# A change to a kernel

A Trainium2 kernel in raw Bass. Each change is traced through the code before it is run; then its result is given, and at the end why.

## The inputs

From the reference program:

~~~python
kernel_name = 'mk_decoder_preln_d1_seqx_r8_d7a0a1'
~~~

The reference program's inputs, by name, type and shape:

~~~text
x: float32 [8, 128, 512]
ctx_4096: float32 [8, 128, 512]
mask_BxSxS2_bk0: bool [8, 128, 128]
L0_attn_A_log: float32 [512, 16]
L0_attn_D: float32 [512]
L0_attn_x_proj_w: float32 [48, 512]
L0_attn_dt_proj_w: float32 [512, 16]
L0_attn_dt_proj_b: float32 [512]
L0_xattn_position_bias: float32 [32, 128, 128]
L0_xattn_ln_weight: float32 [512]
L0_xattn_w_q: float32 [4096, 512]
L0_xattn_w_k: float32 [4096, 512]
L0_xattn_w_v: float32 [4096, 512]
L0_xattn_w_out: float32 [512, 4096]
L0_ffn_W: float32 [512, 512]
L0_ffn_b: float32 [512]
L0_ffn_A: float32 [16, 16, 512]
L0_ffn_B: float32 [16, 512, 16]
L0_ffn_probs: float32 [16]
~~~

## The kernel

This version passes the check below. Parts that the changes do not touch are left out, as marked.

~~~python
from contextlib import ExitStack
import concourse.bass as bass
from concourse import mybir
F32 = mybir.dt.float32
F32R = mybir.dt.float32r
BF16 = mybir.dt.bfloat16
U8 = mybir.dt.uint8
ALU = mybir.AluOpType
ACT = mybir.ActivationFunctionType
AX_X = mybir.AxisListType.X
P = 128
B = 8
S = 128
D = 512
C = D // P
T = B * S
H = 32
N = 16
R = 16
RX = R + 2 * N
G = 4
NG = H // G
HB = B // 2
HT = HB * S
KP = 2 * G
SUMS = KP + B
STEPS = 2 * H
TRI = 3
NSTEP = 2 * N
E = 16
ER = E * 16 // P
WARM = 40
ENTRY = 4
KZ = 12
Y_AT = KP
EARLY = 11
EPS = 1e-5
MASKED = -1e30
def slot(g, j):
    more = 0
    if g >= 1:
        more += min(j + 1, HB) if g == 1 and j < HB else HB + 1
        more += 0 if g == 1 and j < KP else min(j - KP + 1, C) if g == 1 else C
    if g >= 5:
        more += min(j + 1, HB) if g == 5 else HB
    if g >= 7 or g == 6 and j >= KP:
        more += min(j - KP + 1, C) if g == 6 else C
    return SUMS * g + j + more
XT = [slot(1, b) - 1 for b in range(HB)]
XP = slot(1, HB) - 1
DT = [slot(1, KP + c) - 1 for c in range(C)]
YT = [slot(5, b) - 1 for b in range(HB)]
ZT = [slot(6, KP + c) - 1 for c in range(C)]
LOOP_GROUPS = (2, 5)
HOOKS = (24, 26)
T_SUM, T_TR, T_XP, T_DT, T_EXP = 273, 45, 340, 85, 234
def due(s):
    single = {**{t: T_TR for t in XT + YT + ZT}, **{t: T_DT for t in DT}, XP: T_XP}
    e = EARLY + sum(single.get(t, T_SUM) for t in range(XT[0] + 1, s)) // T_EXP
    return min(C * NSTEP, e - sum(e > C * k for k in HOOKS))
EXP_AT = DT[-1] + 2
LOG_AT = next(s for s in range(slot(1, 0), slot(NG, 0)) if due(s) >= 11 * C - 2)
def split_slot(m):
    return slot(m // 2, 2) if m % 2 else slot(m // 2 - 1, KP + 2)
def decoder_layer(nc, a):
    k_dram = nc.dram_tensor("k_scratch", (STEPS, P, HT), F32, kind="Internal").ap()
    v_dram = nc.dram_tensor("v_scratch", (STEPS, P, HT), F32, kind="Internal").ap()
    xp_dram = nc.dram_tensor("xp_scratch", (2, 2, N, HT), F32, kind="Internal").ap()
    v_dram_g = v_dram.rearrange("(q h) p x -> q p h x", h=G)
    with ExitStack() as whole:
        def sb(stack, name, shape, dt=F32, side="left"):
            return stack.enter_context(nc.sbuf_tensor(name, shape, dt, side=side))
        pair = range(2)
        acc = whole.enter_context(nc.psum_tensor("acc", [P, 4, 512], F32))
        misc = whole.enter_context(nc.psum_tensor("misc", [P, 4, 512], F32))
        psT, psO, psQ, psS = (acc[:, i, :] for i in range(4))
        four = [psQ, psS, psT, psO]
        b_ps = [acc[:, 2], acc[:, 3]]
        h_ps = misc[:, :, :].rearrange("p c t -> p (c t)")
        base = sb(whole, "base", [P, B, D])
        ident = sb(whole, "ident", [P, P])
        maskadd = sb(whole, "maskadd", [P, B, S], BF16)
        anykey = sb(whole, "anykey", [P, B])
        lnw = sb(whole, "lnw", [P, C])
        stats = sb(whole, "stats", [P, B, 6])
        mv = sb(whole, "mv", [P, B, 2])
        var = sb(whole, "var", [P, 2, B])
        rstd = sb(whole, "rstd", [P, 2, B])
        mix = sb(whole, "mix", [P, 2, B])
        minus_half = sb(whole, "minus_half", [P, 2, B])
        with ExitStack() as first:
            xpw = sb(first, "xpw", [P, C, RX])
            dtw = sb(first, "dtw", [R, D])
            maskraw = sb(first, "maskraw", [P, B, S], U8)
            rest = sb(first, "rest", [P, C, HT])
        with ExitStack() as heads:
            wq_raw = [sb(heads, f"wq_raw{i}", [P, C, P]) for i in pair]
            wq_hi = [sb(heads, f"wq_hi{i}", [P, C, P], F32R) for i in pair]
            wq_lo = [sb(heads, f"wq_lo{i}", [P, C, P], F32R) for i in pair]
        sb(whole, "early_end", [P, 6, C * P])
        with ExitStack() as scan:
            dt_ = sb(scan, "dt_", [P, 2, C, HB, S])
            u = sb(scan, "u", [P, 2, C, HB, S])
            w = sb(scan, "w", [P, 2, C, HB, S])
            dA = [sb(scan, f"dA{i}", [P, C, HB, S]) for i in pair]
            bc = [sb(scan, f"bc{i}", [P, 2, HT]) for i in range(TRI)]
            y = sb(scan, "y", [P, B, C, S])
            negA = sb(scan, "negA", [P, C, N])
            dskip = sb(scan, "dskip", [P, C])
            dtb = sb(scan, "dtb", [P, C])
# ... lines 111 to 142 left out
        wo_hi = [sb(whole, f"wo_hi{i}", [P, D], F32R, "right") for i in pair]
        wo_lo = [sb(whole, f"wo_lo{i}", [P, D], F32R, "right") for i in pair]
        q_sb = [sb(whole, f"q_sb{i}", [P, HT], F32, "right") for i in pair]
        weff_hi = sb(whole, "weff_hi", [P, C, D], F32R, "right")
        weff_lo = sb(whole, "weff_lo", [P, C, D], F32R, "right")
        sb(whole, "st_end", [P, 6, HT], F32, "right")
        zf_hi = sb(whole, "zf_hi", [P, C, T], F32R, "right")
        zf_lo = sb(whole, "zf_lo", [P, C, T], F32R, "right")
        y_tok = y[:, :, :, :].rearrange("p b c s -> p b (c s)")
        def y_half(half):
            return y[:, half * HB:(half + 1) * HB].rearrange("p b c s -> p c b s")
        z_raw = u[:, :, :, :, :].rearrange("p h c b s -> p h c (b s)")
        xp_sb = base[:, 0:2, :]
        ctx_raw = base[:, :, :].rearrange("p (c h) t -> p c (h t)", c=C)
        def sem(name):
            return whole.enter_context(nc.semaphore(name))
        x_in = [sem(f"x_in{i}") for i in range(2)]
        ctx_in = [sem(f"ctx_in{i}") for i in range(C)]
        params_in, wraw_in = sem("params_in"), sem("wraw_in")
        x_again = [sem(f"x_again{i}") for i in range(2)]
        k_stored = [sem(f"k_stored{i}") for i in range(2)]
        v_stored = [sem(f"v_stored{i}") for i in range(2)]
        xp_stored = sem("xp_stored")
        bc_in = [sem(f"bc_in{i}") for i in range(TRI)]
        wq_in = [sem(f"wq_in{i}") for i in pair]
        wo_in = [sem(f"wo_in{i}") for i in pair]
        kb_in = [sem(f"kb_in{i}") for i in pair]
        v_in = [sem(f"v_in{i}") for i in pair]
        ffn_in, out_stored = sem("ffn_in"), sem("out_stored")
        ident_set, ident_done, mask_done = sem("ident_set"), sem("ident_done"), sem("mask_done")
        ctx_hi_done, ctx_lo_done = sem("ctx_hi_done"), sem("ctx_lo_done")
        wk_hi_0, wk_lo_0 = sem("wk_hi_0"), sem("wk_lo_0")
        w_hi_done, w_lo_done = sem("w_hi_done"), sem("w_lo_done")
        sum_done, sum_evac = sem("sum_done"), sem("sum_evac")
        ln_stats, ln_var, ln_root, half_set = sem("ln_stats"), sem("ln_var"), sem("ln_root"), sem("half_set")
        ln_neg, mix_ready, base_mixed = sem("ln_neg"), sem("mix_ready"), sem("base_mixed")
        ln1_done = sem("ln1_done")
        xt_ps, xt_evac, xp_ps, xp_evac, dt_ps = sem("xt_ps"), sem("xt_evac"), sem("xp_ps"), sem("xp_evac"), sem("dt_ps")
        sp_max, sp_abs, sp_exp = sem("sp_max"), sem("sp_abs"), sem("sp_exp")
        sp_log, sp_rest, sp_done, u_done = sem("sp_log"), sem("sp_rest"), sem("sp_done"), sem("u_done")
        a_exp, a_neg, sp_one = sem("a_exp"), sem("a_neg"), sem("sp_one")
        y_ready, da_free, da_ready = sem("y_ready"), sem("da_free"), sem("da_ready")
        y0_done, b_ready = sem("y0_done"), sem("b_ready")
        dbx_done, prod_done = sem("dbx_done"), sem("prod_done")
        yt_ps, yt_evac, x1_done, zn_done = sem("yt_ps"), sem("yt_evac"), sem("x1_done"), sem("zn_done")
        zt_ps, z_evac = sem("zt_ps"), sem("z_evac")
        z_hi_done, z_lo_done = sem("z_hi_done"), sem("z_lo_done")
        wq_hi_done, wq_lo_done = sem("wq_hi_done"), sem("wq_lo_done")
        wo_hi_done, wo_lo_done = sem("wo_hi_done"), sem("wo_lo_done")
        q_done, q_evac, s_done, sb_done = sem("q_done"), sem("q_evac"), sem("s_done"), sem("sb_done")
# ... lines 193 to 216 left out
        def known(g):
            return isinstance(g, int)
        def runs(g):
            return not known(g) or 0 <= g < STEPS
        def in_count(g, p, n):
            return n * (g // 2 + 1) if known(g) else n // 2 * (g - p) + n
        def slot_of(g, j):
            return slot(g, j) if known(g) else SUMS * g + j + slot(LOOP_GROUPS[0], 0) - SUMS * LOOP_GROUPS[0]
        @block.sync
        def _(sp):
            for c in range(C):
                sp.dma_start(wraw[:, c], a["wk"][0][:, c]).then_inc(ctx_in[c], 16)
                sp.dma_start(ctx_raw[:, c], a["ctxT"][:, c]).then_inc(ctx_in[c], 16)
            for i in range(2):
                sp.dma_start(y_tok[:, HB * i:HB * (i + 1)],
                             a["x"][HB * i:HB * (i + 1)].rearrange("b t d -> t b d")).then_inc(x_in[i], 16)
                if i == 0:
                    for dst, src in ((negA, "A_log"), (dskip, "D"), (dtb, "dt_b"), (xpw, "xp_w"), (dtw, "dt_w"), (lnw, "ln_w")):
                        sp.dma_start(dst[:], a[src]).then_inc(params_in, 16)
            sp.dma_start(maskraw[:], a["mask"].rearrange("b q k -> q b k")).then_inc(params_in, 16)
            def k_store(g, j):
                sp.wait_ge(sum_evac, slot_of(g, j) + 1)
                sp.dma_start(k_dram[H * (j % 2) + G * g + j // 2], kst[j % 2][:]).then_inc(k_stored[j % 2], 16)
            def v_store(g, q):
                sp.wait_ge(sum_evac, slot_of(g, KP + 2 * q + 1) + 1)
                sp.dma_start(v_dram_g[NG * (q // 2) + g, :, :, 2 * P * (q % 2):2 * P * (q % 2 + 1)],
                             vst[q % 2][:, :, :, :].rearrange("p h b d -> p h (b d)")).then_inc(v_stored[q % 2], 16)
            def load_w(w_of_group, c):
                sp.dma_start(wraw[:, c], w_of_group[:, c]).then_inc(wraw_in, 16)
            def load_x(b):
                sp.dma_start(base[:, b], a["x"][b]).then_inc(x_again[b // HB], 16)
            def k_group(g, at=5, x_half=None):
                for j in range(KP):
                    k_store(g, j)
                    if x_half is not None and j < HB:
                        load_x(x_half * HB + j)
                    if j == at and not (known(g) and g == NG - 1):
                        sp.wait_ge(w_lo_done, 2 * g + 1)
                        for c in range(C):
                            load_w(a["wk"][g + 1], c)
            def v_group(g, at=2):
                for q in range(4):
                    v_store(g, q)
                    if q == at:
                        sp.wait_ge(w_lo_done, 2 * g + 2)
                        for c in range(C):
                            load_w(a["wv"][g + 1], c)
# ... lines 264 to 273 left out
            def load_wq(h, p):
                sp.dma_start(wq_raw[p][:], a["wq"][h]).then_inc(wq_in[p], 16)
            def load_kb(g, h, p):
                sp.dma_start(k_sb[p][:], k_dram[g]).then_inc(kb_in[p], 16)
                sp.dma_start(bias[p][:], a["pbias"][h]).then_inc(kb_in[p], 16)
            sp.wait_ge(sp_done, 2)
            for g in range(2):
                load_wq(g, g)
            sp.wait_ge(sum_evac, DT[-1] + 1)
            sp.wait_ge(xp_stored, 32)
            for g in range(5, NG - 1):
# ... lines 285 to 292 left out
            sp.wait_ge(w_lo_done, 2 * NG - 1)
            sp.wait_ge(y_ready, NSTEP - 1)
            load_kb(0, 0, 0)
            def head(g, half):
                return g % H if known(g) else g - H * half
            def step(g, par, half):
# ... lines 299 to 313 left out
                if known(g) and g == H - 2:
                    sp.wait_ge(y_ready, NSTEP - 1 + HB)
                    sp.dma_start(ffn_w[:], a["ffn_w"]).then_inc(ffn_in, 16)
                    sp.dma_start(ea_sb[:], a["ffn_a"]).then_inc(ffn_in, 16)
# ... lines 318 to 321 left out
            def behind(g):
                if g in (0, 2):
                    v_store(NG - 1, 2 + g // 2)
                if g == 3:
                    for i in range(2):
                        sp.wait_ge(v_stored[i], 16 * 2 * NG)
            pipeline(sp, step, behind)
            for b in range(B):
                sp.wait_ge(out_ready, b + 1)
                sp.dma_start(a["out"][b], base[:, b]).then_inc(out_stored, 16)
            sp.wait_ge(out_stored, 16 * B)
        @block.tensor
        def _(pe):
            def three(out, w_hi, w_lo, m_hi, m_lo, first, last):
                pe.matmul(out, w_hi, m_hi, start=first, stop=False)
                pe.matmul(out, w_hi, m_lo, start=False, stop=False)
                return pe.matmul(out, w_lo, m_hi, start=False, stop=last)
            def bank_of(s):
                return s if s < 4 else s % 2
            def wait_bank(g, j):
                if known(g) and slot(g, j) < 6:
                    pe.wait_ge(sum_evac, slot(g, j) - 3)
                else:
                    pe.wait_ge(sum_evac, slot_of(g, j) - 1)
            def parity(g, j):
                return slot(g if known(g) else LOOP_GROUPS[0], j) % 2
            def k_sum(g, j):
                wait_bank(g, j)
                hd, half = slice(j // 2 * P, (j // 2 + 1) * P), slice(j % 2 * HT, (j % 2 + 1) * HT)
                for c in range(C):
                    mm = three(acc[:, parity(g, j)], wk_hi[:, c, hd], wk_lo[:, c, hd], ctx_hi[:, c, half], ctx_lo[:, c, half],
                               c == 0, c == C - 1)
                mm.then_inc(sum_done, 1)
            def v_sum(g, b):
                wait_bank(g, KP + b)
                tok = slice(b * S, (b + 1) * S)
                for c in range(C):
                    mm = three(acc[:, parity(g, KP + b)], ctx_hi[:, c, tok], ctx_lo[:, c, tok], wv_hi[:, c], wv_lo[:, c],
                               c == 0, c == C - 1)
                mm.then_inc(sum_done, 1)
# ... lines 362 to 364 left out
            for c in range(C):
# ... lines 366 to 370 left out
                for j in range(4):
                    w_part, m_part = slice(j // 2 * P, (j // 2 + 1) * P), slice(j % 2 * HT, (j % 2 + 1) * HT)
                    pe.matmul(acc[:, j], wk_lo[:, c, w_part], ctx_hi[:, c, m_part], start=False, stop=False)
                pe.wait_ge(ctx_lo_done, c + 1)
                for j in range(4):
                    w_part, m_part = slice(j // 2 * P, (j // 2 + 1) * P), slice(j % 2 * HT, (j % 2 + 1) * HT)
                    mm = pe.matmul(acc[:, j], wk_hi[:, c, w_part], ctx_lo[:, c, m_part], start=False, stop=(c == C - 1))
                    if c == C - 1:
                        mm.then_inc(sum_done, 1)
            def x_transpose(b, out):
                pe.wait_ge(ln1_done, b + 1)
                for c in range(C):
                    mm = pe.transpose(out[:, c * S:(c + 1) * S], y_tok[:, b, c * P:(c + 1) * P], ident[:])
                return mm
            def x_proj(half, out):
                for c in range(C):
                    mm = pe.matmul(out[0:RX], xpw[:, c], y[:, half * HB:(half + 1) * HB, c, :], start=(c == 0), stop=(c == C - 1))
                return mm
            def dt_proj(half, c, out):
                return pe.matmul(out, dtw[:, c * P:(c + 1) * P], xp_sb[0:R, half], start=True, stop=True)
            k_sum(0, 4)
            for b in range(HB):
                x_transpose(b, misc[:, b]).then_inc(xt_ps, 1)
            k_sum(0, 5)
            pe.wait_ge(params_in, 16 * 7)
            pe.wait_ge(xt_evac, HB)
            x_proj(0, misc[:, 0]).then_inc(xp_ps, 1)
            k_sum(0, 6)
            pe.wait_ge(xp_evac, 1)
            for c in range(C):
                dt_proj(0, c, misc[:, c]).then_inc(dt_ps, 1)
            k_sum(0, 7)
            def k_group(g, js=range(KP)):
                pe.wait_ge(w_lo_done, 2 * g)
                for j in js:
                    k_sum(g, j)
            def v_group(g, bs=range(B)):
                pe.wait_ge(w_lo_done, 2 * g + 1)
                for b in bs:
                    v_sum(g, b)
            v_group(0)
            pe.wait_ge(w_lo_done, 2)
            for b in range(HB):
                pe.wait_ge(sum_evac, XT[b] - 1)
                x_transpose(HB + b, acc[:, XT[b] % 2]).then_inc(sum_done, 1)
                k_sum(1, b)
            pe.wait_ge(sum_evac, XP - 1)
            x_proj(1, acc[:, XP % 2]).then_inc(sum_done, 1)
            k_group(1, range(HB, KP))
            pe.wait_ge(w_lo_done, 3)
            for c in range(C):
                pe.wait_ge(sum_evac, max(DT[c] - 1, XP + 1))
                dt_proj(1, c, acc[:, DT[c] % 2]).then_inc(sum_done, 1)
                v_sum(1, c)
            v_group(1, range(C, B))
            with pe.Fori(*LOOP_GROUPS) as g:
                k_group(g)
                v_group(g)
            def y_transpose(b, out):
                for c in range(C):
                    mm = pe.transpose(out[:, c * P:(c + 1) * P], y[:, b, c], ident[:])
                return mm
            def z_transpose(half, c, out):
                for b in range(HB):
                    if c == 0:
                        pe.wait_ge(zn_done, half * HB + b + 1)
                    mm = pe.transpose(out[:, b * S:(b + 1) * S], y_tok[:, half * HB + b, c * P:(c + 1) * P], ident[:])
                return mm
            pe.wait_ge(y_ready, N)
            pe.wait_ge(w_lo_done, 2 * 5)
            for b in range(HB):
                pe.wait_ge(sum_evac, YT[b] - 1)
                y_transpose(b, acc[:, YT[b] % 2]).then_inc(sum_done, 1)
                k_sum(5, b)
# ... lines 445 to 448 left out
            for c in range(C):
                pe.wait_ge(sum_evac, ZT[c] - 1)
                z_transpose(0, c, acc[:, ZT[c] % 2]).then_inc(sum_done, 1)
                v_sum(6, c)
            v_group(6, range(C, B))
            k_group(NG - 1)
            for b in range(HB):
                pe.wait_ge(y_ready, NSTEP + b)
                y_transpose(HB + b, misc[:, b]).then_inc(yt_ps, 1)
            v_group(NG - 1, range(KZ - KP))
# ... lines 459 to 462 left out
            def weff_sum_of(c):
                if c == 0:
                    pe.wait_ge(eb_done, ER)
                    pe.wait_ge(q_evac, STEPS)
                else:
                    pe.wait_ge(weff_sum, c)
                for e in range(ER):
                    mm = pe.matmul(psQ, ea_sb[:, e, c * P:(c + 1) * P], eb_sb[:, e], start=(e == 0), stop=(e == ER - 1))
                mm.then_inc(weff_ps, 1)
            def f_input(half, *free):
                for c in range(C):
                    pe.wait_ge(*free[c])
                    out = misc[:, c] if half else four[c]
                    for b in range(HB):
                        if c == 0:
                            pe.wait_ge(ln3_done, half * HB + b + 1)
                        mm = pe.transpose(out[:, b * S:(b + 1) * S], xn[:, half * HB + b, c * P:(c + 1) * P], ident[:])
                    mm.then_inc(zf_ps, 1)
# ... lines 481 to 544 left out
            def behind(g):
                if g == 0:
                    v_sum(NG - 1, KZ - KP)
                    v_sum(NG - 1, KZ - KP + 1)
                if g == 1:
                    v_sum(NG - 1, B - 2)
                if g == 2:
                    pe.wait_ge(pt_evac, 1)
                    v_sum(NG - 1, B - 1)
# ... lines 554 to 570 left out
        def _(act):
            def of_half(half):
                return slice(half * HB, (half + 1) * HB)
            def split_w(m, hi):
                act.wait_ge(wraw_in, 16 * C * m)
                act.activation(hi[:], wraw[:], ACT.Copy).then_inc(w_hi_done, 1)
            def bank(s):
                act.wait_ge(sum_done, s + 1)
                return acc[:, s if s < 4 else s % 2]
            def k_copy(g, j):
                if g or j >= 2:
                    act.wait_ge(k_stored[j % 2], 16 * (KP // 2 * g + j // 2))
                act.activation(kst[j % 2][:], bank(slot(g, j)), ACT.Copy).then_inc(sum_evac, 1)
            def v_copy(g, b):
                q = b // 2
                if g or q >= 2:
                    act.wait_ge(v_stored[q % 2], 16 * (2 * g + q // 2))
                act.activation(vst[q % 2][:, :, b % 2], bank(slot(g, KP + b)).rearrange("p (h d) -> p h d", d=P),
                               ACT.Copy).then_inc(sum_evac, 1)
            def xt_copy(b):
                act.wait_ge(xt_ps, b + 1)
                act.activation(y_tok[:, b], misc[:, b], ACT.Copy).then_inc(xt_evac, 1)
            def xp_store(half):
                act.dma_start(xp_dram[half].rearrange("a n t -> (a n) t"), xp_sb[R:RX, half]).then_inc(xp_stored, 16)
            def dA_exp(k, c):
                half, n = k // N, k % N
                if n == 0 and c == 0:
                    act.wait_ge(sp_done, half + 1)
                act.wait_ge(da_free, k + 1)
                act.activation(dA[k % 2][:, c, :, 1:S], dt_[:, half, c, :, 1:S],
                               ACT.Exp, scale=negA[:, c, n:n + 1]).then_inc(da_ready, 1)
            def load_bc(k):
                if k >= TRI:
                    act.wait_ge(prod_done, k - TRI + 1)
                    act.wait_ge(b_ready, k - TRI + 1)
                act.wait_ge(xp_stored, 16 * (k // N + 1))
                act.dma_start(bc[k % TRI][:], xp_dram[k // N, :, k % N].partition_broadcast(P)).then_inc(bc_in[k % TRI], 16)
            def b_copy(k):
                act.wait_ge(bc_in[k % TRI], 16 * (k // TRI + 1))
                if k >= 2:
                    act.wait_ge(dbx_done, k - 1)
                act.activation(b_ps[k % 2], bc[k % TRI][:, 0], ACT.Copy).then_inc(b_ready, 1)
            def softplus_1(kind, part):
                e = u[:, 1, 2 * part:2 * part + 2]
                if kind == "exp":
                    act.wait_ge(sum_evac, DT[-1] + 1)
                    act.activation(e, e, ACT.Exp, scale=-1.0).then_inc(sp_exp, 1)
                else:
                    act.wait_ge(sp_rest, 3)
                    act.activation(e, e, ACT.Ln, bias=1.0).then_inc(sp_log, 1)
            def y0_copy(half, cs):
                act.wait_ge(u_done, half + 1)
                for c in cs:
                    act.activation(y[:, of_half(half), c], y[:, of_half(half), c], ACT.Copy,
                                   scale=dskip[:, c:c + 1]).then_inc(y0_done, 1)
            def exps(done, upto):
                for e in range(done, upto):
                    k, c = e // C, e % C
                    dA_exp(k, c)
                    if c == 1 and TRI - 1 <= k < NSTEP - 1:
                        load_bc(k + 1)
                    if c == 0 and k:
                        b_copy(k)
                    if c == C - 1:
                        if k == 15:
                            y0_copy(1, range(C))
                return max(done, upto)
            act.wait_ge(ident_done, 1)
            act.activation(anykey[:, 0:1], ident[:, 0:1], ACT.Exp)
            for c in range(C):
                act.wait_ge(ctx_in[c], 32)
                act.activation(wk_hi[:, c], wraw[:, c], ACT.Copy).then_inc(wk_hi_0, 1)
                act.activation(ctx_hi[:, c], ctx_raw[:, c], ACT.Copy).then_inc(ctx_hi_done, 1)
            for j in range(5):
                k_copy(0, j)
            for b in range(HB):
                xt_copy(b)
            split_w(1, wv_hi)
            act.wait_ge(params_in, 16 * 7)
            act.activation(negA[:], negA[:], ACT.Exp).then_inc(a_exp, 1)
            act.wait_ge(a_exp, 1)
            act.activation(negA[:], negA[:], ACT.Copy, scale=-1.0).then_inc(a_neg, 1)
            k_copy(0, 5)
            act.wait_ge(xp_ps, 1)
            act.activation(xp_sb[0:RX, 0], misc[0:RX, 0], ACT.Copy).then_inc(xp_evac, 1)
            act.wait_ge(xp_evac, 1)
            xp_store(0)
            k_copy(0, 6)
            for k in range(TRI):
                load_bc(k)
            for part in range(2):
                cs = slice(2 * part, 2 * part + 2)
                for c in range(2 * part, 2 * part + 2):
                    act.wait_ge(sp_max, c + 1)
                    act.activation(w[:, 0, c], misc[:, c], ACT.Abs, bias=dtb[:, c:c + 1]).then_inc(sp_abs, 1)
                act.wait_ge(sp_abs, 2 * part + 2)
                act.activation(w[:, 0, cs], w[:, 0, cs], ACT.Exp, scale=-1.0).then_inc(sp_exp, 1)
# ... lines 668 to 672 left out
            act.activation(mix[:, 0, 0:1], negA[:, 0, 0:1], ACT.Exp)
            act.wait_ge(sum_evac, 4)
            b_copy(0)
            act.wait_ge(a_neg, 1)
# ... lines 677 to 679 left out
            v_copy(0, 3)
            y0_copy(0, range(2))
            v_copy(0, 4)
            y0_copy(0, range(2, C))
            emitted = exps(emitted, C + 2)
            v_copy(0, 5)
            emitted = exps(emitted, 2 * C)
            v_copy(0, 6)
            v_copy(0, 7)
            def xt_slot(b):
                act.activation(y_tok[:, HB + b], bank(XT[b]), ACT.Copy).then_inc(sum_evac, 1)
            def xp_slot():
                act.activation(xp_sb[0:RX, 1], bank(XP)[0:RX], ACT.Copy).then_inc(sum_evac, 1)
                act.wait_ge(sum_evac, XP + 1)
                xp_store(1)
            def dt_slot(c):
                r = bank(DT[c]).rearrange("p (b s) -> p b s", s=S)
                act.activation(dt_[:, 1, c], r, ACT.Relu, bias=dtb[:, c:c + 1])
                act.activation(u[:, 1, c], r, ACT.Abs, bias=dtb[:, c:c + 1]).then_inc(sum_evac, 1)
            def yt_slot(b):
                act.activation(y_tok[:, b], bank(YT[b]), ACT.Copy).then_inc(sum_evac, 1)
            def new_base_0(b):
                act.wait_ge(zn_done, b + 1)
                act.wait_ge(mix_ready, 1)
                act.activation(base[:, b], base[:, b], ACT.Identity, scale=mix[:, 1, b:b + 1], bias=mix[:, 0, b:b + 1]).then_inc(base_mixed, 1)
            def z_slot(c):
                act.activation(z_raw[:, 0, c], bank(ZT[c]), ACT.Copy, scale=lnw[:, c:c + 1]).then_inc(sum_evac, 1)
            def z_high(half, cs):
                act.activation(z_hi[:, half, cs], z_raw[:, half, cs], ACT.Copy).then_inc(z_hi_done, 1)
            def split_wq(g, p):
                act.wait_ge(wq_in[p], in_count(g, p, 16))
                if not known(g) or g > 1:
                    act.wait_ge(q_done, g - 1)
                act.activation(wq_hi[p][:], wq_raw[p][:], ACT.Copy).then_inc(wq_hi_done, 1)
            for g in range(1, NG):
                for j in range(SUMS if g < NG - 1 else KZ):
# ... lines 716 to 726 left out
                    if g == 6 and j == KP + C:
                        act.wait_ge(sum_evac, ZT[-1] + 1)
                        z_high(0, slice(0, C))
                    if g == NG - 1 and 3 <= j < 3 + HB:
                        new_base_0(j - 3)
                    if g == NG - 1 and j == Y_AT:
                        for b in range(HB):
                            act.wait_ge(yt_ps, b + 1)
                            act.activation(y_tok[:, HB + b], misc[:, b], ACT.Copy).then_inc(yt_evac, 1)
                    if g == NG - 1 and j == KP:
                        split_wq(0, 0)
# ... lines 738 to 752 left out
            for c in range(C):
                act.wait_ge(zt_ps, c + 1)
                act.activation(z_raw[:, 1, c], misc[:, c], ACT.Copy, scale=lnw[:, c:c + 1]).then_inc(z_evac, 1)
            def split_wo(g, p):
                act.wait_ge(wo_in[p], in_count(g, p, 16))
                if not known(g) or g > 1:
                    act.wait_ge(o_done, g - 1)
                act.activation(wo_hi[p][:], wo_raw[p][:], ACT.Copy).then_inc(wo_hi_done, 1)
            def step(g, par, half):
                p = par % 2
                if runs(g):
                    act.wait_ge(q_done, g + 1)
                    if not known(g) or g > 1:
                        act.wait_ge(s_done, g - 1)
                    act.activation(q_sb[p][:], psQ, ACT.Copy).then_inc(q_evac, 1)
                if runs(g) and runs(g + 1):
                    split_wq(g + 1, 1 - p)
# ... lines 770 to 780 left out
                if runs(g - 2):
                    act.wait_ge(pv_done, g - 1)
                    if not known(g) or g > 3:
                        act.wait_ge(o_done, g - 3)
                    act.activation(ot_hi[p][:], psO, ACT.Copy).then_inc(ot_hi_done, 1)
                if known(g) and g == STEPS:
                    high_weff(range(2))
            def high_weff(cs):
                for c in cs:
                    act.wait_ge(weff_sum, c + 1)
                    act.activation(weff_hi[:, c], ffn_w[:, c], ACT.Copy).then_inc(weff_hi_done, 1)
            def behind(g):
                if g == 0:
                    for j in range(KZ, KZ + 2):
                        v_copy(NG - 1, j - KP)
                    act.wait_ge(z_evac, C)
                    z_high(1, slice(0, C))
                if g == 1:
                    v_copy(NG - 1, B - 2)
                if g == 2:
                    v_copy(NG - 1, B - 1)
            pipeline(act, step, behind)
            high_weff(range(3, C))
            for half in range(2):
                for c in range(C):
                    act.wait_ge(zf_ps, C * half + c + 1)
                    act.activation(zf_hi[:, c, half * HT:(half + 1) * HT], misc[:, c] if half else four[c],
                                   ACT.Copy).then_inc(zf_hi_done, 1)
        @block.vector
        def _(dve):
            links = [0]
            def link(ins):
                links[0] += 1
                ins.then_inc(dve_chain, 1)
                dve.wait_ge(dve_chain, links[0])
            def of_half(half):
                return slice(half * HB, (half + 1) * HB)
            def moments(tile, half):
                bs = range(half * HB, (half + 1) * HB)
                for b in bs:
                    last = dve.bn_stats(stats[:, b], tile[:, b])
                link(last)
                for b in bs:
                    last = dve.bn_aggr(mv[:, b], stats[:, b])
                last.then_inc(ln_stats, 1)
            def norm(out, tile, b, kind=0):
                return dve.tensor_scalar(out, tile, mv[:, b, 0:1], rstd[:, kind, b:b + 1], ALU.subtract, ALU.mult)
            for c in range(C):
                dve.wait_ge(ctx_hi_done, c + 1)
                dve.tensor_tensor(ctx_lo[:, c], ctx_raw[:, c], ctx_hi[:, c].bitcast(F32), ALU.subtract).then_inc(ctx_lo_done, 1)
            def ln1_moments(half):
                dve.wait_ge(x_in[half], 16)
                moments(y_tok, half)
            def ln1_norm(half):
                dve.wait_ge(ln_root, half + 1)
                for b in range(half * HB, (half + 1) * HB):
                    norm(y_tok[:, b], y_tok[:, b], b).then_inc(ln1_done, 1)
            ln1_moments(0)
            ln1_norm(0)
            ln1_moments(1)
            dve.wait_ge(params_in, 16 * 7)
            dve.tensor_scalar(maskadd[:], maskraw[:], 1.0, -MASKED, ALU.subtract, ALU.mult).then_inc(mask_done, 1)
            dve.tensor_reduce(anykey[:], maskraw[:], AX_X, ALU.max).then_inc(mask_done, 1)
            for i in pair:
                dve.memset(dA[i][:, :, :, 0:1], 0.0).then_inc(da_free, 1)
            ln1_norm(1)
            for c in range(C):
                dve.wait_ge(dt_ps, c + 1)
                dve.tensor_scalar(dt_[:, 0, c], misc[:, c].rearrange("p (b s) -> p b s", s=S),
                                  dtb[:, c:c + 1], 0.0, ALU.add, ALU.max).then_inc(sp_max, 1)
            def flat(t):
                return t.rearrange("p c b s -> p (c b s)")
            rest_f = rest[:, :, :].rearrange("p c t -> p (c t)")
            for part in range(2):
                e, r = flat(w[:, 0, 2 * part:2 * part + 2]), rest_f[:, part * 2 * HT:(part + 1) * 2 * HT]
                dve.wait_ge(sp_exp, part + 1)
                link(dve.tensor_scalar(r, e, 1.0, -1.0, ALU.add, ALU.add))
                dve.tensor_tensor(r, e, r, ALU.subtract).then_inc(sp_rest, 1)
            dve.wait_ge(sp_rest, 2)
            dve.wait_ge(sp_max, C)
# ... lines 861 to 865 left out
            def every(t):
                return t.unsqueeze(1).to_broadcast([P, C, HT])
            def cols(t):
                return t.rearrange("p c b s -> p c (b s)")
            def dbx(k):
                half, n = k // N, k % N
                dve.wait_ge(b_ready, k + 1)
                if n == 0:
                    dve.wait_ge(u_done, half + 1)
                if k:
                    dve.wait_ge(prod_done, k)
                dve.tensor_tensor(misc[:, :, :], cols(u[:, half]), every(b_ps[k % 2]), ALU.mult).then_inc(dbx_done, 1)
            def scan_step(k):
                dve.wait_ge(da_ready, C * (k + 1))
                dve.wait_ge(dbx_done, k + 1)
                dve.tensor_tensor_scan(h_ps, flat(dA[k % 2][:, :, :, :]), h_ps, 0.0, ALU.mult, ALU.add).then_inc(da_free, 1)
            def times_c(k):
                dve.wait_ge(bc_in[k % TRI], 16 * (k // TRI + 1))
                if k >= 2:
                    dve.wait_ge(y_ready, k - 1)
                dve.wait_ge(da_free, k + 3)
                dve.tensor_tensor(cols(w[:, k % 2]), misc[:, :, :], every(bc[k % TRI][:, 1]), ALU.mult).then_inc(prod_done, 1)
            def x1_sum_1():
                dve.wait_ge(x_again[1], 16 * HB)
                dve.wait_ge(yt_evac, HB)
                dve.tensor_tensor(base[:, of_half(1)], base[:, of_half(1)], y_tok[:, of_half(1)], ALU.add).then_inc(x1_done, 1)
            def x1_moments(half):
                dve.wait_ge(x1_done, half + 1)
                moments(base, half)
            def z_norm(half):
                dve.wait_ge(ln_root, 3 + half)
                for b in range(half * HB, (half + 1) * HB):
                    norm(y_tok[:, b], base[:, b], b, 1).then_inc(zn_done, 1)
            def new_base_1():
                dve.wait_ge(zn_done, B)
                dve.wait_ge(mix_ready, 2)
                for b in range(HB, B):
                    last = dve.tensor_scalar(base[:, b], base[:, b], mix[:, 1, b:b + 1], mix[:, 0, b:b + 1], ALU.mult, ALU.add)
                link(last)
            for k in range(NSTEP):
# ... lines 906 to 911 left out
                times_c(k)
            dve.wait_ge(y_ready, NSTEP - 1)
            dve.wait_ge(prod_done, NSTEP)
            for b in range(HB):
                dve.tensor_tensor(y[:, HB + b], y[:, HB + b], w[:, (NSTEP - 1) % 2, :, b], ALU.add).then_inc(y_ready, 1)
            x1_sum_1()
            x1_moments(1)
            z_norm(1)
            new_base_1()
            def step(g, par, half):
# ... lines 922 to 929 left out
                if runs(g - 1):
# ... lines 931 to 936 left out
                    dve.wait_ge(sb_done, g)
                    dve.tensor_reduce(negm[q][:], prob[q][:], AX_X, ALU.max, negate=True).then_inc(mx_done, 1)
                if known(g):
                    if g - 3 == H - 1:
# ... lines 941 to 957 left out
                if runs(g - 2):
                    dve.wait_ge(ot_hi_done, g - 1)
                    dve.tensor_tensor(ot_lo[p][:], psO, ot_hi[p][:].bitcast(F32), ALU.subtract).then_inc(ot_lo_done, 1)
            def add_sums(half):
                dve.wait_ge(o_done, (half + 1) * H)
                if half == 0:
                    dve.wait_ge(base_mixed, HB)
                for b in range(HB):
                    i = half * HB + b
                    dve.scalar_tensor_tensor(base[:, i], misc[:, b], anykey[:, i:i + 1], base[:, i], ALU.mult,
                                             ALU.add).then_inc(x2_done, 1)
            def sum_weff(c):
                dve.wait_ge(weff_ps, c + 1)
                dve.tensor_tensor(ffn_w[:, c], ffn_w[:, c], psQ, ALU.add).then_inc(weff_sum, 1)
            def low_weff(cs):
                for c in cs:
                    dve.wait_ge(weff_hi_done, c + 1)
                    dve.tensor_tensor(weff_lo[:, c], ffn_w[:, c], weff_hi[:, c].bitcast(F32), ALU.subtract).then_inc(weff_lo_done, 1)
            def moments_3(half):
                dve.wait_ge(x2_done, (half + 1) * HB)
                moments(base, half)
            def norm_3(bs):
                if bs[0] % HB == 0:
                    dve.wait_ge(ln_root, 5 + bs[0] // HB)
                for b in bs:
                    norm(xn[:, b], base[:, b], b).then_inc(ln3_done, 1)
            def f_split(half):
                for c in range(C):
                    dve.wait_ge(zf_hi_done, C * half + c + 1)
                    dve.tensor_tensor(zf_lo[:, c, half * HT:(half + 1) * HT], misc[:, c] if half else four[c],
                                      zf_hi[:, c, half * HT:(half + 1) * HT].bitcast(F32), ALU.subtract).then_inc(zf_lo_done, 1)
            def finish(bs):
                for b in bs:
                    dve.wait_ge(bias_added, b + 1)
                    dve.wait_ge(f_done, b + 1)
                    dve.tensor_tensor(base[:, b], base[:, b], four[b % HB], ALU.add).then_inc(out_ready, 1)
            def behind(g):
                if g == 0:
                    dve.wait_ge(z_hi_done, 2)
                    dve.tensor_tensor(z_lo[:, 1], z_raw[:, 1], z_hi[:, 1].bitcast(F32), ALU.subtract).then_inc(z_lo_done, 1)
            pipeline(dve, step, behind)
            low_weff(range(2, C))
            f_split(0)
            add_sums(1)
            moments_3(1)
            norm_3(range(HB, B))
            finish(range(2))
            f_split(1)
            finish(range(2, B))
        @block.gpsimd
        def _(pool):
            pool.memset(ident[:], 0.0).then_inc(ident_set, 1)
            pool.wait_ge(ident_set, 1)
            pool.affine_select(out=ident[:], in_=ident[:], compare_op=ALU.not_equal, fill=1.0, base=0,
                               pattern=[[-1, P]], channel_multiplier=1).then_inc(ident_done, 1)
            for c in range(C):
                pool.wait_ge(wk_hi_0, c + 1)
                pool.tensor_tensor(wk_lo[:, c], wraw[:, c], wk_hi[:, c].bitcast(F32), ALU.subtract).then_inc(wk_lo_0, 1)
            pool.memset(minus_half[:], -0.5).then_inc(half_set, 1)
            pool.wait_ge(half_set, 1)
            def inverse_root(n, half, both=False):
                bs = slice(half * HB, (half + 1) * HB)
                kinds = slice(0, 2) if both else 0
                pool.wait_ge(ln_stats, n)
                if both:
                    pool.tensor_scalar(var[:, 1, bs], mv[:, bs, 1], 1.0 + EPS, EPS * EPS, ALU.mult, ALU.add)
                pool.tensor_scalar(var[:, 0, bs], mv[:, bs, 1], 1.0, EPS, ALU.mult, ALU.add).then_inc(ln_var, 1)
                pool.wait_ge(ln_var, n)
                pool.tensor_tensor(rstd[:, kinds, bs], var[:, kinds, bs], minus_half[:, kinds, bs], ALU.pow).then_inc(ln_root, 1)
                if both:
                    pool.wait_ge(ln_root, n)
                    pool.tensor_scalar(mix[:, 1, bs], rstd[:, 0, bs], 1.0, 1.0, ALU.mult, ALU.add)
                    pool.tensor_scalar(var[:, 0, bs], mv[:, bs, 0], -1.0, 1.0, ALU.mult, ALU.mult).then_inc(ln_neg, 1)
                    pool.wait_ge(ln_neg, half + 1)
                    pool.tensor_tensor(mix[:, 0, bs], var[:, 0, bs], rstd[:, 0, bs], ALU.mult).then_inc(mix_ready, 1)
            inverse_root(1, 0)
            inverse_root(2, 1)
            def low_w(m, hi, lo):
                pool.wait_ge(w_hi_done, m)
                pool.tensor_tensor(lo[:], wraw[:], hi[:].bitcast(F32), ALU.subtract).then_inc(w_lo_done, 1)
            def low_z():
                pool.wait_ge(z_hi_done, 1)
                pool.tensor_tensor(z_lo[:, 0], z_raw[:, 0], z_hi[:, 0].bitcast(F32), ALU.subtract).then_inc(z_lo_done, 1)
            def softplus_1(part):
                e, r = u[:, 1], dt_[:, 1]
                v = rest[:, :, :].rearrange("p c (b s) -> p c b s", s=S)
                if part == "rounded":
                    pool.wait_ge(sp_exp, 4)
                    pool.tensor_scalar(v, e, 1.0, -1.0, ALU.add, ALU.add).then_inc(sp_one, 1)
                elif part == "rest":
                    pool.wait_ge(sp_one, 1)
                    pool.tensor_tensor(v, e, v, ALU.subtract).then_inc(sp_rest, 1)
                elif part == "log":
                    pool.wait_ge(sp_rest, 3)
                    pool.wait_ge(sp_log, 3)
                    pool.tensor_tensor(v, v, e, ALU.add).then_inc(sp_one, 1)
                elif part == "sum":
                    pool.wait_ge(sp_one, 2)
                    pool.tensor_tensor(r, r, v, ALU.add).then_inc(sp_done, 1)
                else:
                    pool.wait_ge(sp_done, 2)
                    pool.tensor_tensor(e, r, y_half(1), ALU.mult).then_inc(u_done, 1)
            def x1_sum_0():
                pool.wait_ge(x_again[0], 16 * HB)
                pool.wait_ge(sum_evac, YT[-1] + 1)
                pool.tensor_tensor(base[:, 0:HB], base[:, 0:HB], y_tok[:, 0:HB], ALU.add).then_inc(x1_done, 1)
            def add_y(k):
                half = k // N
                if k % N == 0:
                    pool.wait_ge(y0_done, C * (half + 1))
                else:
                    pool.wait_ge(y_ready, k)
                pool.wait_ge(prod_done, k + 1)
                pool.tensor_tensor(y_half(half), y_half(half), w[:, k % 2], ALU.add).then_inc(y_ready, 1)
                if k == 6:
                    softplus_1("rounded")
                if k == 7:
                    softplus_1("rest")
                if k == 10:
                    softplus_1("log")
                if k == 11:
                    softplus_1("sum")
                if k == 12:
                    softplus_1("times_x")
                if k == HOOKS[0] - 2:
                    x1_sum_0()
                if k == HOOKS[0]:
# ... lines 1085 to 1099 left out
            def low_wq(g, p):
                pool.wait_ge(wq_hi_done, g + 1)
                pool.tensor_tensor(wq_lo[p][:], wq_raw[p][:], wq_hi[p][:].bitcast(F32), ALU.subtract).then_inc(wq_lo_done, 1)
            low_wq(0, 0)
            inverse_root(4, 1, True)
            def step(g, par, half):
# ... lines 1106 to 1118 left out
                if runs(g - 2):
                    pool.wait_ge(wo_hi_done, g - 1)
                    pool.tensor_tensor(wo_lo[p][:], wo_raw[p][:], wo_hi[p][:].bitcast(F32), ALU.subtract).then_inc(wo_lo_done, 1)
            def step_and_tail(g, par, half):
                step(g, par, half)
                if known(g) and g == STEPS - 2:
                    inverse_root(5, 0)
                if known(g) and g == H + 1:
                    pool.wait_ge(ffn_in, 16 * 6)
                    for e in range(ER):
                        pool.tensor_scalar(eb_sb[:, e], eb_sb[:, e], eprob[:, e:e + 1], 1.0, ALU.mult, ALU.mult).then_inc(eb_done, 1)
                if known(g) and STEPS <= g <= STEPS + 1:
                    add_bias(0, range(2 * (g - STEPS), 2 * (g - STEPS) + 2))
            def add_bias(half, bs):
                pool.wait_ge(ln3_done, (half + 1) * HB)
                for b in bs:
                    b += half * HB
                    pool.tensor_tensor(base[:, b], base[:, b], ffn_b[:], ALU.add).then_inc(bias_added, 1)
            pipeline(pool, step_and_tail)
            inverse_root(6, 1)
            add_bias(1, range(HB))
def kernel(**inputs):
# ... lines 1141 to 1144 left out
    def chunks(m):
        m = np.asarray(m)
        return m.reshape(m.shape[0] // P, P, -1).transpose(1, 0, 2)
    def groups(m, heads):
        m = np.asarray(m)
        return m.reshape(H // heads, heads * P, C, P).transpose(0, 3, 2, 1)
# ... lines 1151 to 1173 left out
    for name, v in arrays.items():
        v = np.ascontiguousarray(v)
        given[f"in_{name}"] = v
        a[name] = nc.dram_tensor(f"in_{name}", v.shape, mybir.dt.from_np(v.dtype), kind="ExternalInput").ap()
    a["out"] = nc.dram_tensor("out_x", x.shape, F32, kind="ExternalOutput").ap()
# ... lines 1179 to 1182 left out
~~~

## The check

Each version is built for the chip and then run in the instruction-level simulator with its race detector on. The run must end, and the outputs must be finite and agree with the reference within bounds. A version can fail by a data race, a semaphore race, a deadlock, NaN or inf, wrong values, a read of memory that it has not written, or a refusal by the build. The simulator fills memory that was never written with NaN and refuses most reads of bytes that still belong to an earlier tile.

## Change 1, to the kernel above

~~~diff
--- before.py
+++ after.py
@@ -30,6 +30,7 @@
 E = 16
 ER = E * 16 // P
 WARM = 40
+R3 = 96
 ENTRY = 4
 KZ = 12
 Y_AT = KP
@@ -77,6 +78,10 @@
         four = [psQ, psS, psT, psO]
         b_ps = [acc[:, 2], acc[:, 3]]
         h_ps = misc[:, :, :].rearrange("p c t -> p (c t)")
+        with ExitStack() as proj:
+            xp_sb = sb(proj, "xp_sb", [P, 2, HT])
+            xp3 = sb(proj, "xp3", [P, HT], F32R)
+            dtw3 = sb(proj, "dtw3", [P, D], F32R)
         base = sb(whole, "base", [P, B, D])
         ident = sb(whole, "ident", [P, P])
         maskadd = sb(whole, "maskadd", [P, B, S], BF16)
@@ -90,7 +95,7 @@
         minus_half = sb(whole, "minus_half", [P, 2, B])
         with ExitStack() as first:
             xpw = sb(first, "xpw", [P, C, RX])
-            dtw = sb(first, "dtw", [R, D])
+            dtw = sb(first, "dtw", [P, D])
             maskraw = sb(first, "maskraw", [P, B, S], U8)
             rest = sb(first, "rest", [P, C, HT])
         with ExitStack() as heads:
@@ -152,7 +157,6 @@
         def y_half(half):
             return y[:, half * HB:(half + 1) * HB].rearrange("p b c s -> p c b s")
         z_raw = u[:, :, :, :, :].rearrange("p h c b s -> p h c (b s)")
-        xp_sb = base[:, 0:2, :]
         ctx_raw = base[:, :, :].rearrange("p (c h) t -> p c (h t)", c=C)
         def sem(name):
             return whole.enter_context(nc.semaphore(name))
@@ -177,6 +181,8 @@
         ln_stats, ln_var, ln_root, half_set = sem("ln_stats"), sem("ln_var"), sem("ln_root"), sem("half_set")
         ln_neg, mix_ready, base_mixed = sem("ln_neg"), sem("mix_ready"), sem("base_mixed")
         ln1_done = sem("ln1_done")
+        xp_hi_done, xp_lo_done, dtw_in = sem("xp_hi_done"), sem("xp_lo_done"), sem("dtw_in")
+        rows_set, dtw_hi_done = sem("rows_set"), sem("dtw_hi_done")
         xt_ps, xt_evac, xp_ps, xp_evac, dt_ps = sem("xt_ps"), sem("xt_evac"), sem("xp_ps"), sem("xp_evac"), sem("dt_ps")
         sp_max, sp_abs, sp_exp = sem("sp_max"), sem("sp_abs"), sem("sp_exp")
         sp_log, sp_rest, sp_done, u_done = sem("sp_log"), sem("sp_rest"), sem("sp_done"), sem("u_done")
@@ -231,8 +237,11 @@
                 sp.dma_start(y_tok[:, HB * i:HB * (i + 1)],
                              a["x"][HB * i:HB * (i + 1)].rearrange("b t d -> t b d")).then_inc(x_in[i], 16)
                 if i == 0:
-                    for dst, src in ((negA, "A_log"), (dskip, "D"), (dtb, "dt_b"), (xpw, "xp_w"), (dtw, "dt_w"), (lnw, "ln_w")):
+                    for dst, src in ((negA, "A_log"), (dskip, "D"), (dtb, "dt_b"), (xpw, "xp_w"), (lnw, "ln_w")):
                         sp.dma_start(dst[:], a[src]).then_inc(params_in, 16)
+            sp.wait_ge(rows_set, 1)
+            for i in range(3):
+                sp.dma_start(dtw[32 * i:32 * i + R], a["dt_w"]).then_inc(dtw_in, 16)
             sp.dma_start(maskraw[:], a["mask"].rearrange("b q k -> q b k")).then_inc(params_in, 16)
             def k_store(g, j):
                 sp.wait_ge(sum_evac, slot_of(g, j) + 1)
@@ -387,16 +396,20 @@
                     mm = pe.matmul(out[0:RX], xpw[:, c], y[:, half * HB:(half + 1) * HB, c, :], start=(c == 0), stop=(c == C - 1))
                 return mm
             def dt_proj(half, c, out):
-                return pe.matmul(out, dtw[:, c * P:(c + 1) * P], xp_sb[0:R, half], start=True, stop=True)
+                cols = slice(c * P, (c + 1) * P)
+                if half:
+                    return pe.matmul(out, dtw3[0:R3, cols], xp3[0:R3], start=True, stop=True)
+                return pe.matmul(out, dtw[0:R, cols], xp_sb[0:R, 0], start=True, stop=True)
             k_sum(0, 4)
             for b in range(HB):
                 x_transpose(b, misc[:, b]).then_inc(xt_ps, 1)
             k_sum(0, 5)
-            pe.wait_ge(params_in, 16 * 7)
+            pe.wait_ge(params_in, 16 * 6)
             pe.wait_ge(xt_evac, HB)
             x_proj(0, misc[:, 0]).then_inc(xp_ps, 1)
             k_sum(0, 6)
             pe.wait_ge(xp_evac, 1)
+            pe.wait_ge(dtw_in, 16 * 3)
             for c in range(C):
                 dt_proj(0, c, misc[:, c]).then_inc(dt_ps, 1)
             k_sum(0, 7)
@@ -418,6 +431,7 @@
             x_proj(1, acc[:, XP % 2]).then_inc(sum_done, 1)
             k_group(1, range(HB, KP))
             pe.wait_ge(w_lo_done, 3)
+            pe.wait_ge(xp_lo_done, 1)
             for c in range(C):
                 pe.wait_ge(sum_evac, max(DT[c] - 1, XP + 1))
                 dt_proj(1, c, acc[:, DT[c] % 2]).then_inc(sum_done, 1)
@@ -646,7 +660,7 @@
             for b in range(HB):
                 xt_copy(b)
             split_w(1, wv_hi)
-            act.wait_ge(params_in, 16 * 7)
+            act.wait_ge(params_in, 16 * 6)
             act.activation(negA[:], negA[:], ACT.Exp).then_inc(a_exp, 1)
             act.wait_ge(a_exp, 1)
             act.activation(negA[:], negA[:], ACT.Copy, scale=-1.0).then_inc(a_neg, 1)
@@ -689,7 +703,13 @@
             def xt_slot(b):
                 act.activation(y_tok[:, HB + b], bank(XT[b]), ACT.Copy).then_inc(sum_evac, 1)
             def xp_slot():
-                act.activation(xp_sb[0:RX, 1], bank(XP)[0:RX], ACT.Copy).then_inc(sum_evac, 1)
+                r = bank(XP)
+                act.wait_ge(rows_set, 2)
+                act.wait_ge(dtw_in, 16 * 3)
+                act.activation(dtw3[0:R3], dtw[0:R3], ACT.Copy)
+                for i in range(3):
+                    act.activation(xp3[32 * i:32 * i + R], r[0:R], ACT.Copy)
+                act.activation(xp_sb[0:RX, 1], r[0:RX], ACT.Copy).then_inc(sum_evac, 1)
                 act.wait_ge(sum_evac, XP + 1)
                 xp_store(1)
             def dt_slot(c):
@@ -838,7 +858,7 @@
             ln1_moments(0)
             ln1_norm(0)
             ln1_moments(1)
-            dve.wait_ge(params_in, 16 * 7)
+            dve.wait_ge(params_in, 16 * 6)
             dve.tensor_scalar(maskadd[:], maskraw[:], 1.0, -MASKED, ALU.subtract, ALU.mult).then_inc(mask_done, 1)
             dve.tensor_reduce(anykey[:], maskraw[:], AX_X, ALU.max).then_inc(mask_done, 1)
             for i in pair:
@@ -1010,6 +1030,7 @@
             pool.wait_ge(ident_set, 1)
             pool.affine_select(out=ident[:], in_=ident[:], compare_op=ALU.not_equal, fill=1.0, base=0,
                                pattern=[[-1, P]], channel_multiplier=1).then_inc(ident_done, 1)
+            pool.memset(dtw[0:R3], 0.0).then_inc(rows_set, 1)
             for c in range(C):
                 pool.wait_ge(wk_hi_0, c + 1)
                 pool.tensor_tensor(wk_lo[:, c], wraw[:, c], wk_hi[:, c].bitcast(F32), ALU.subtract).then_inc(wk_lo_0, 1)
@@ -1032,6 +1053,15 @@
                     pool.tensor_tensor(mix[:, 0, bs], var[:, 0, bs], rstd[:, 0, bs], ALU.mult).then_inc(mix_ready, 1)
             inverse_root(1, 0)
             inverse_root(2, 1)
+            pool.wait_ge(ctx_lo_done, C)
+            pool.memset(xp3[0:R3].bitcast(F32), 0.0).then_inc(rows_set, 1)
+            def low_xp():
+                pool.wait_ge(sum_evac, XP + 1)
+                pool.wait_ge(y_ready, 2)
+                pool.tensor_tensor(dtw3[64:64 + R], dtw[64:64 + R], dtw3[64:64 + R].bitcast(F32), ALU.subtract).then_inc(dtw_hi_done, 1)
+                pool.wait_ge(dtw_hi_done, 1)
+                pool.tensor_tensor(xp3[0:R], xp_sb[0:R, 1], xp3[0:R].bitcast(F32), ALU.subtract).then_inc(xp_lo_done, 1)
+                pool.wait_ge(xp_lo_done, 1)
             def low_w(m, hi, lo):
                 pool.wait_ge(w_hi_done, m)
                 pool.tensor_tensor(lo[:], wraw[:], hi[:].bitcast(F32), ALU.subtract).then_inc(w_lo_done, 1)
@@ -1069,6 +1099,8 @@
                     pool.wait_ge(y_ready, k)
                 pool.wait_ge(prod_done, k + 1)
                 pool.tensor_tensor(y_half(half), y_half(half), w[:, k % 2], ALU.add).then_inc(y_ready, 1)
+                if k == 1:
+                    low_xp()
                 if k == 6:
                     softplus_1("rounded")
                 if k == 7:
~~~

### Trace

**Step 1, the hunks.**
- `R3 = 96` is a new constant.
- A `proj` stack opens and closes before `base`. It holds `xp_sb` [P,2,HT], `xp3` [P,HT] F32R and `dtw3` [P,D] F32R. The old view `xp_sb = base[:, 0:2, :]` goes.
- `dtw` grows from 16 rows to 128 rows at the same bytes per partition.
- New semaphores: `xp_hi_done` (no printed user), `xp_lo_done`, `dtw_in`, `rows_set`, `dtw_hi_done`.
- SP: `dt_w` leaves the `params_in` list. Three copies go to rows 0, 32 and 64 under `dtw_in`, after `rows_set` 1.
- PE: `dt_proj(1, ...)` uses 96 rows of `dtw3` and `xp3`. Waits are added on `dtw_in` and `xp_lo_done`.
- ACT, DVE and PE: the `params_in` threshold drops from 7 to 6.
- ACT: `xp_slot` writes `dtw3`, three row blocks of `xp3`, and `xp_sb`.
- Pool: memsets of `dtw` and `xp3`, and `low_xp` after `add_y(1)`.

**Step 2, where the new tensors lie.** `proj` is closed before `base = sb(whole, ...)`, so `base` starts at the same address. In bytes per partition, `xp_sb` is 4096 (0 to 4095), `xp3` is 2048 (4096 to 6143) and `dtw3` is 2048 (6144 to 8191). `base` is 16384. Hence `xp_sb` covers `base[:, 0:2]` as before, `xp3` covers `base[:, 2]` and `dtw3` covers `base[:, 3]`. The left side does not grow. The last two also overlay `ctx_raw[:, 1]`.

**Step 3, does the `xp3` memset hit live `ctx_raw` bytes?** Readers of `ctx_raw` are ACT (`ctx_hi`) and DVE (`ctx_lo`). DVE waits `ctx_hi_done` c+1 before each `ctx_lo`, and Pool does `pool.wait_ge(ctx_lo_done, C)` before the memset. Both readers are behind that wait. ACT writes `dtw3` only after `rows_set` 2, which inherits the same order.

**Step 4, are these bytes overwritten by `load_x` too early?** SP has `sp.wait_ge(sum_evac, DT[-1] + 1)` and `xp_stored` 32 ahead of the `range(5, NG - 1)` loop. The last `dt_proj(1, 3)` reads `dtw3` and `xp3`, raises `sum_done`, and ACT evacuates it into `sum_evac`. Pool's reads precede `xp_lo_done`, which PE waited on. All readers are therefore done; the exact `load_x` calls are among the omitted lines, but they served `xp_sb` with the same lifetime end.

**Step 5, `dtw` in the `first` region.** 768 + 2048 + 1024 + 8192 = 12032 bytes, unchanged, under `early_end` of 12288. The overlaid `wq_raw` is loaded after `sp_done` 2. The last reads of `dtw` are ACT in `xp_slot` and Pool in `low_xp` at k = 1. `sp_done` 2 comes from Pool at k = 11, after Pool waited on both.

**Step 6, counts.** `params_in` now gets five parameters plus the mask, 6 × 16, and the three printed waits say `16 * 6`. `dtw_in` gets 48, and both waiters take the full 48, as the Trainium skill's DMA page requires when transfers share a semaphore. SP waits for `rows_set` 1 before the copies, so the memset of rows 0 to 95 cannot overwrite them. That memset depends only on earlier Pool work on `ident`, so SP is not held in a cycle.

**Step 7, first writers of every row of the K = 96 matmul.** `dtw3[0:96]` is copied from `dtw[0:96]`: weights in 0-15, 32-47, 64-79 and zeros elsewhere. `xp3[0:96]` is zeroed, then ACT writes rows 0-15, 32-47 and 64-79. No row is left unwritten.

**Step 8, the arithmetic.** After `low_xp`, `dtw3` holds hi, hi, lo and `xp3` holds lo, hi, hi. The product sum is hi·lo + hi·hi + lo·hi, the same three terms as `three`. Pool's second subtraction reads `xp3[0:R]` while it still holds hi, and `xp_sb[0:R, 1]` as full fp32. The `dtw` source rows 64-79 keep the full weight. The values agree with a split fp32 product.

**Step 9, order from ACT to Pool to PE.** Only the last activation of `xp_slot` carries `sum_evac`. The Trainium skill's TensorE page calls ACT strict FIFO, and the four earlier writes touch bytes that no later one in the slot reads. Pool waits `sum_evac` ≥ XP + 1. PE waits `xp_lo_done` 1, behind which Pool waited `dtw_hi_done` 1. Both Pool writes are covered. `xp_store(1)` reads rows 16-47 of `xp_sb` after ACT's own wait, and Pool only reads rows 0-15.

**Step 10, does `low_xp` deadlock?** slot(1,0) = 17, so XT = 16, 18, 20, 22, XP = 24, DT = 29, 31, 33, 35. Pool stops after `add_y(1)` until `sum_evac` reaches 25. `add_y(1)` needs `prod_done` 2, hence `da_ready` 8 and `b_ready` 2. ACT emits 2C = 8 exps before `v_copy(0, 6)`, so this is reachable. While Pool stands, `y_ready` is 2. DVE can pass `times_c(3)`; `times_c(4)` asks for 3. `due(24)` = 11 + 1227 // 234 = 16, so ACT needs exps only up to k = 3 before slot 24. `dA_exp(3, ·)` asks `da_free` 4, that is scan 1, and `load_bc(4)` asks `prod_done` 2. ACT is not held.

**Step 11, does PE reach slot 24?** `k_sum(1, b)` follows `pe.wait_ge(w_lo_done, 2)`, so `low_w(2)` must precede `low_xp` on Pool. The call sites of `low_w` are omitted, so this order is not shown; it stays a risk. PE asks for `w_lo_done` 3 only after slot 28, and Pool can do it after `low_xp`. At slot 29 PE waits for `xp_lo_done`, which depends on slot 24 alone.

**Step 12, banks.** XP is 24, bank 0. ACT makes four reads of it before `sum_evac`; PE meanwhile fills slot 25 in bank 1, and slot 26 waits for `sum_evac` 25. There is no collision.

**Step 13, operand legality.** Start partitions are 0, 32 and 64. Each Pool op has its operands in one quadrant. ACT moves PSUM rows 0-15 to SBUF rows 32 and 64, reached through start addresses. Pool never names PSUM. The matmul has both operands in F32R, starting at partition 0, with 512 columns in one bank. The memset goes through `bitcast(F32)` into an F32R tensor that a matmul reads. Zero is exact in either form, but whether a builder check on rounded producers objects is a question on which the Trainium skill does not say.

**Step 14, weighing.** No printed line yields a fault. The riskiest new access is PE's read of `xp3[0:96]`, closed by `pe.wait_ge(xp_lo_done, 1)` behind `pool.wait_ge(sum_evac, XP + 1)`. What remains is the unseen position of `low_w(2)` (a deadlock if late) and the bitcast memset (a refusal). The forecast is a pass.

Verdict before the run: it passes the check (chance of passing: 72 in 100).

### Result

The version passed the check.

## Why change 1 passed

A near version failed with a data race:

~~~text
RaceCondition: Serialization hazard (Pool instruction with Q7 core 4 reading SBUF partitions 64-79 then Pool instruction with Q7 core 0 reading SBUF partitions 64-79): the earlier instruction is Pool instruction #22 and engine Pool is only synchronized with Pool instructions through #21 when the current instruction issues; two Q7 cores both reading, or both writing, the same 16 SBUF partitions at the same time can corrupt data and hang the Pool engine (seen on trn2 hardware). Make the Pool engine wait for the earlier instruction's completion before it issues the current one.
Earlier instruction:
[cut]
~~~

From that version to this one:

~~~diff
--- before.py
+++ after.py
@@ -1058,6 +1058,9 @@
             def low_xp():
                 pool.wait_ge(sum_evac, XP + 1)
-                pool.tensor_tensor(dtw3[64:64 + R], dtw[64:64 + R], dtw3[64:64 + R].bitcast(F32), ALU.subtract)
+                pool.wait_ge(y_ready, 2)
+                pool.tensor_tensor(dtw3[64:64 + R], dtw[64:64 + R], dtw3[64:64 + R].bitcast(F32), ALU.subtract).then_inc(dtw_hi_done, 1)
+                pool.wait_ge(dtw_hi_done, 1)
                 pool.tensor_tensor(xp3[0:R], xp_sb[0:R, 1], xp3[0:R].bitcast(F32), ALU.subtract).then_inc(xp_lo_done, 1)
+                pool.wait_ge(xp_lo_done, 1)
             def low_w(m, hi, lo):
                 pool.wait_ge(w_hi_done, m)
~~~

The easiest place to break is Pool's first subtraction in `low_xp`. `add_y(1)` starts at partition 0, so Q7 core 4 serves 64-79. `dtw3[64:64 + R]` starts at 64, so core 0 serves the same rows. The rule, from the message, is that two Q7 cores may not both read, or both write, the same 16 partitions at once; Pool must wait for the earlier completion. The near version had only `pool.wait_ge(sum_evac, XP + 1)`, which says nothing about `add_y(1)`: ACT's path to slot 24 needs `prod_done` 2 but not `y_ready` 2. The message's #22 is likely `add_y(1)`, and #21 `add_y(0)`, since `add_y(1)` waits for `y_ready` 1. The added `pool.wait_ge(y_ready, 2)` is met by `add_y(1)`'s own increment and closes the pair.

The reverse pair, core 0 in the subtraction and core 4 in the next full-height Pool instruction, is closed by `pool.wait_ge(dtw_hi_done, 1)`. The second subtraction starts at 0, so core 0 stays on its usual rows. By this rule `pool.wait_ge(xp_lo_done, 1)` inside Pool looks unneeded there (not run without it). PE's read of all 96 rows is covered by its own `xp_lo_done` wait, since Pool had already waited for `sum_evac` ≥ XP + 1 and for `dtw_hi_done`.

On a chip. No chip run of this version is shown, and a pass in the simulator leaves that open.

The trace in hindsight. The forecast was right. Steps 7 to 10 decided it: every row is written, the three products are the right ones, and slot 24 cannot hang. The trace never asked which Q7 core serves a Pool operand starting at 64, so the risk that broke the near version stayed unexamined, although step 10 worked through `add_y(1)` and `y_ready` 2.

Step 13 is false in "Each Pool op has its operands in one quadrant": the memsets of `dtw[0:R3]` and `xp3[0:R3]` cover partitions 0-95, three quadrants. Step 11 is false in "which depends on slot 24 alone": `low_xp` also waits for `y_ready` 2, so `xp_lo_done` depends on `add_y(1)` too, which step 10 shows to be reachable.

Steps 4 and 11 rested on left-out lines (`load_x` and `low_w` call sites). The result settles for the check that `low_w(2)` comes early enough, that `load_x` does not race, and that the build accepts the memset through `bitcast(F32)`.

To carry over. When a change adds a Pool instruction whose operand starts at a partition other than 0, count its Q7 cores from that start, and check that Pool waits for completion between it and each Pool instruction before or after it in which another core touches the same 16 partitions, both reading or both writing.
